# Second-tile layer-2 accumulation split and moved earlier in the schedule, with its PSUM home, its input waits and the output-turn step rearranged

A Trainium2 kernel in raw Bass, reviewed for correctness before it was run.

## The reference

~~~python
import numpy as np
import jax
import jax.numpy as jnp
def _softmax(x, axis=-1):
    return jax.nn.softmax(x, axis=axis)
def _gelu(x):
    return jax.nn.gelu(x, approximate=True)
def _silu(x):
    return jax.nn.silu(x)
def _sigmoid(x):
    return jax.nn.sigmoid(x)
def _layernorm(x, axis=-1, eps=1e-05):
    m = jnp.mean(x, axis=axis, keepdims=True)
    v = jnp.var(x, axis=axis, keepdims=True)
    return (x - m) / jnp.sqrt(v + eps)
def _scatter_add(tgt, idx, src, axis=0):
    return tgt.at[idx].add(src)
def _segment_sum(src, seg, n):
    return jax.ops.segment_sum(src, seg, n)
kernel_name = 'mk_dlrm_tower_d1_rec_r8_4334e6'
def setup_inputs(seed: int=0):
    np.random.seed(seed)
    _w = jnp.asarray
    def _rec_inputs():
        import jax
        import jax.numpy as jnp
        _tk = jax.random.key(seed)
        dense_ctx = jax.random.normal(jax.random.fold_in(_tk, 190), (512, 16), jnp.float32)
        ids = jnp.stack([jax.random.randint(jax.random.fold_in(_tk, 200 + f), (512,), 0, v, jnp.int32) for f, v in enumerate([125000, 12500, 12500, 1250, 12500, 1000, 12500, 1250, 1250, 12500, 1000, 12500, 1000, 1250, 12500, 1250, 1250, 1250, 1250, 12500, 1250, 1250, 1250, 1000, 1000, 1000, 1250])], axis=1)
        tbl_0 = 0.05 * jax.random.normal(jax.random.fold_in(_tk, 500 + 0), (125000, 128), jnp.float32)
        tbl_1 = 0.05 * jax.random.normal(jax.random.fold_in(_tk, 500 + 1), (12500, 128), jnp.float32)
        tbl_2 = 0.05 * jax.random.normal(jax.random.fold_in(_tk, 500 + 2), (12500, 128), jnp.float32)
        tbl_3 = 0.05 * jax.random.normal(jax.random.fold_in(_tk, 500 + 3), (1250, 128), jnp.float32)
        tbl_4 = 0.05 * jax.random.normal(jax.random.fold_in(_tk, 500 + 4), (12500, 128), jnp.float32)
        tbl_5 = 0.05 * jax.random.normal(jax.random.fold_in(_tk, 500 + 5), (1000, 128), jnp.float32)
        tbl_6 = 0.05 * jax.random.normal(jax.random.fold_in(_tk, 500 + 6), (12500, 128), jnp.float32)
        tbl_7 = 0.05 * jax.random.normal(jax.random.fold_in(_tk, 500 + 7), (1250, 128), jnp.float32)
        tbl_8 = 0.05 * jax.random.normal(jax.random.fold_in(_tk, 500 + 8), (1250, 128), jnp.float32)
        tbl_9 = 0.05 * jax.random.normal(jax.random.fold_in(_tk, 500 + 9), (12500, 128), jnp.float32)
        tbl_10 = 0.05 * jax.random.normal(jax.random.fold_in(_tk, 500 + 10), (1000, 128), jnp.float32)
        tbl_11 = 0.05 * jax.random.normal(jax.random.fold_in(_tk, 500 + 11), (12500, 128), jnp.float32)
        tbl_12 = 0.05 * jax.random.normal(jax.random.fold_in(_tk, 500 + 12), (1000, 128), jnp.float32)
        tbl_13 = 0.05 * jax.random.normal(jax.random.fold_in(_tk, 500 + 13), (1250, 128), jnp.float32)
        tbl_14 = 0.05 * jax.random.normal(jax.random.fold_in(_tk, 500 + 14), (12500, 128), jnp.float32)
        tbl_15 = 0.05 * jax.random.normal(jax.random.fold_in(_tk, 500 + 15), (1250, 128), jnp.float32)
        tbl_16 = 0.05 * jax.random.normal(jax.random.fold_in(_tk, 500 + 16), (1250, 128), jnp.float32)
        tbl_17 = 0.05 * jax.random.normal(jax.random.fold_in(_tk, 500 + 17), (1250, 128), jnp.float32)
        tbl_18 = 0.05 * jax.random.normal(jax.random.fold_in(_tk, 500 + 18), (1250, 128), jnp.float32)
        tbl_19 = 0.05 * jax.random.normal(jax.random.fold_in(_tk, 500 + 19), (12500, 128), jnp.float32)
        tbl_20 = 0.05 * jax.random.normal(jax.random.fold_in(_tk, 500 + 20), (1250, 128), jnp.float32)
        tbl_21 = 0.05 * jax.random.normal(jax.random.fold_in(_tk, 500 + 21), (1250, 128), jnp.float32)
        tbl_22 = 0.05 * jax.random.normal(jax.random.fold_in(_tk, 500 + 22), (1250, 128), jnp.float32)
        tbl_23 = 0.05 * jax.random.normal(jax.random.fold_in(_tk, 500 + 23), (1000, 128), jnp.float32)
        tbl_24 = 0.05 * jax.random.normal(jax.random.fold_in(_tk, 500 + 24), (1000, 128), jnp.float32)
        tbl_25 = 0.05 * jax.random.normal(jax.random.fold_in(_tk, 500 + 25), (1000, 128), jnp.float32)
        tbl_26 = 0.05 * jax.random.normal(jax.random.fold_in(_tk, 500 + 26), (1250, 128), jnp.float32)
        _rk = jax.random.fold_in(_tk, 7)
        W_top1 = 0.0521996 * jax.random.normal(jax.random.fold_in(_tk, 801), (367, 512), jnp.float32)
        W_top2 = 0.0441942 * jax.random.normal(jax.random.fold_in(_tk, 802), (512, 256), jnp.float32)
        W_top3 = 0.0625 * jax.random.normal(jax.random.fold_in(_tk, 803), (256, 1), jnp.float32)
        b_top1 = jnp.zeros((512,), jnp.float32)
        b_top2 = jnp.zeros((256,), jnp.float32)
        return (dense_ctx, ids, tbl_0, tbl_1, tbl_2, tbl_3, tbl_4, tbl_5, tbl_6, tbl_7, tbl_8, tbl_9, tbl_10, tbl_11, tbl_12, tbl_13, tbl_14, tbl_15, tbl_16, tbl_17, tbl_18, tbl_19, tbl_20, tbl_21, tbl_22, tbl_23, tbl_24, tbl_25, tbl_26, W_top1, b_top1, W_top2, b_top2, W_top3)
    dense_ctx, ids, tbl_0, tbl_1, tbl_2, tbl_3, tbl_4, tbl_5, tbl_6, tbl_7, tbl_8, tbl_9, tbl_10, tbl_11, tbl_12, tbl_13, tbl_14, tbl_15, tbl_16, tbl_17, tbl_18, tbl_19, tbl_20, tbl_21, tbl_22, tbl_23, tbl_24, tbl_25, tbl_26, W_top1, b_top1, W_top2, b_top2, W_top3 = _rec_inputs()
    def _L0_rec_setup():
        import jax, jax.numpy as jnp
        import numpy as np
        NUM_FEATURES = 27
        EMBED_DIM = 128
        BATCH = 4096
        key = jax.random.key(seed)
        inputs = jax.random.normal(key, (BATCH, NUM_FEATURES, EMBED_DIM), dtype=jnp.float32)
        return {'inputs': inputs}
    _L0_rec_all = _L0_rec_setup()
    _L0_rec_in = {k: v for k, v in _L0_rec_all.items() if k in ()}
    del _L0_rec_all
    return {'dense_ctx': dense_ctx, 'ids': ids, 'tbl_0': tbl_0, 'tbl_1': tbl_1, 'tbl_2': tbl_2, 'tbl_3': tbl_3, 'tbl_4': tbl_4, 'tbl_5': tbl_5, 'tbl_6': tbl_6, 'tbl_7': tbl_7, 'tbl_8': tbl_8, 'tbl_9': tbl_9, 'tbl_10': tbl_10, 'tbl_11': tbl_11, 'tbl_12': tbl_12, 'tbl_13': tbl_13, 'tbl_14': tbl_14, 'tbl_15': tbl_15, 'tbl_16': tbl_16, 'tbl_17': tbl_17, 'tbl_18': tbl_18, 'tbl_19': tbl_19, 'tbl_20': tbl_20, 'tbl_21': tbl_21, 'tbl_22': tbl_22, 'tbl_23': tbl_23, 'tbl_24': tbl_24, 'tbl_25': tbl_25, 'tbl_26': tbl_26, 'W_top1': W_top1, 'b_top1': b_top1, 'W_top2': W_top2, 'b_top2': b_top2, 'W_top3': W_top3}
def reference(dense_ctx, ids, tbl_0, tbl_1, tbl_2, tbl_3, tbl_4, tbl_5, tbl_6, tbl_7, tbl_8, tbl_9, tbl_10, tbl_11, tbl_12, tbl_13, tbl_14, tbl_15, tbl_16, tbl_17, tbl_18, tbl_19, tbl_20, tbl_21, tbl_22, tbl_23, tbl_24, tbl_25, tbl_26, W_top1, b_top1, W_top2, b_top2, W_top3):
    import jax
    import jax.numpy as jnp
    def _L0_rec_ref(inputs):
        import jax, jax.numpy as jnp
        import numpy as np
        NUM_FEATURES = 27
        EMBED_DIM = 128
        BATCH = 4096
        interactions = jnp.einsum('bnd,bmd->bnm', inputs, inputs)
        n = inputs.shape[1]
        i, j = jnp.triu_indices(n, k=1)
        return interactions[:, i, j]
    e = jnp.stack([tbl_0[ids[:, 0]], tbl_1[ids[:, 1]], tbl_2[ids[:, 2]], tbl_3[ids[:, 3]], tbl_4[ids[:, 4]], tbl_5[ids[:, 5]], tbl_6[ids[:, 6]], tbl_7[ids[:, 7]], tbl_8[ids[:, 8]], tbl_9[ids[:, 9]], tbl_10[ids[:, 10]], tbl_11[ids[:, 11]], tbl_12[ids[:, 12]], tbl_13[ids[:, 13]], tbl_14[ids[:, 14]], tbl_15[ids[:, 15]], tbl_16[ids[:, 16]], tbl_17[ids[:, 17]], tbl_18[ids[:, 18]], tbl_19[ids[:, 19]], tbl_20[ids[:, 20]], tbl_21[ids[:, 21]], tbl_22[ids[:, 22]], tbl_23[ids[:, 23]], tbl_24[ids[:, 24]], tbl_25[ids[:, 25]], tbl_26[ids[:, 26]]], axis=1)
    z = _L0_rec_ref(e)
    z = z.reshape(z.shape[0], -1)
    h = jnp.concatenate([z, dense_ctx], axis=1)
    h = jnp.maximum(h @ W_top1 + b_top1, 0.0)
    h = jnp.maximum(h @ W_top2 + b_top2, 0.0)
    y = h @ W_top3
    return y
_drawn_inputs = setup_inputs
def setup_inputs(seed=0):
    import zlib
    import numpy as np
    out = dict(_drawn_inputs(seed))
    spreads = {'b_top1': (0.0, 0.1), 'b_top2': (0.0, 0.1)}
    factors = {}
    for name, (base, spread) in spreads.items():
        noise = np.random.default_rng([zlib.crc32(name.encode()), seed]).standard_normal(out[name].shape)
        drawn = base * np.exp(spread * noise) if base else spread * noise
        out[name] = jnp.asarray(drawn.astype(out[name].dtype))
    for name, factor in factors.items():
        out[name] = (out[name] * factor).astype(out[name].dtype)
    return out
~~~

## The kernel before

This version passed the check below.

~~~python
import concourse.bass as bass
from concourse import mybir
from contextlib import ExitStack
def dlrm_tower(nc, dense_rows, ids, picked_ids, gathered_tables, picked_tables,
               w1_chunks, b1_cols, w2, b2_cols, b2_row, w3_cols, w3_row, out):
    fp32 = mybir.dt.float32
    fp32r = mybir.dt.float32r
    i32 = mybir.dt.int32
    ALU = mybir.AluOpType
    ACT = mybir.ActivationFunctionType
    P = 128
    FG = len(gathered_tables) - LATE
    FP, B = picked_ids.shape
    F = FG + FP
    D = gathered_tables[0].shape[1]
    T = B // P
    S = 2
    G = P // S
    H = 4 // S
    R = P // H
    Q = S * H
    GH = G // H
    QUADS = []
    TILE_QUADS = []
    for t in range(T):
        features = FG + (LATE if t == 0 else 0)
        QUADS += [(t, list(range(f, min(f + 4, features)))) for f in range(0, features, 4)]
        TILE_QUADS.append(len(QUADS))
    NQ = len(QUADS)
    def looked_up(k):
        return slice(P if k >= FP - LATE else 0, B)
    def how_many(k):
        return B - looked_up(k).start
    GB = 16 // S
    GU = 2 * GB
    U = GH // GU
    DN = dense_rows.shape[0]
    NC = len(CHUNKS)
    PAIR_ROWS = [sum(end - first for step, offset, first, end in chunk) for chunk in CHUNKS]
    DENSE_IN = 2
    DH = DN // DENSE_IN
    ROWS = [n + (DH if c < DENSE_IN else 0) for c, n in enumerate(PAIR_ROWS)]
    N1 = w2.shape[0] // P
    N2 = w2.shape[1] // P
    ORDER = [0, 2, 1, 3]
    V = P
    CH = [t.shape[0] // V for t in picked_tables]
    CM = max(CH)
    WARM_UP = 14
    BY_ACT = [2 if chunks == min(CH) and k > 0 else 3 for k, chunks in enumerate(CH)]
    HOT_SPLIT = 3
    TABLES = 3
    RING = 10
    DUE = [1, 2, 3, 4, 5, 6, 7, 8, 9]
    PROGRESS_AT = [0, 0, 0, 0, 1, 2, 3, 4, 5, 7, 8, 9, 10, 12, 13, 14, 15, 16, 17, 18, 20,
                   21, 22, 23, 24, 25, 26, 27, 28, 29, 30, 31, 32, 33, 34, 35, 36, 37, 38, 39, 40,
                   42, 43, 44, 45, 47, 48, 49, 51, 52, 53, 54, 56, 56, 58, 58, 60, 61, 62, 63, 64, 66]
    DURING_PICKS = len(DUE)
    BY_CHUNK = (0, T - 1)
    L1_SIGNALS = [0, N1, N1 + 2, N1 + 4]
    SP_READS = [(0, 1), (0, 1, 2), (0, 1, 2), (0,)]
    ACT_READS = [(2,), (), (), (1,)]
    POOL_READS = (2,)
    ctx = ExitStack()
    with ctx:
        def sb(name, shape, dt=fp32):
            return ctx.enter_context(nc.sbuf_tensor(name, shape, dt))
        def pb(name, shape, dt=fp32):
            return ctx.enter_context(nc.psum_tensor(name, shape, dt))
        def sem(name):
            return ctx.enter_context(nc.semaphore(name))
        ids_sb = sb("ids_sb", [P, T * FG + LATE], i32)
        pick_ids = sb("pick_ids", [V, TABLES, B], i32)
        row_int = sb("row_int", [V, 2, CM], i32)
        row_no = sb("row_no", [V, 2, CM])
        table = sb("table", [V, TABLES, CM, D])
        parts = sb("parts", [V, 2, 2, CM, D], fp32r)
        hot = sb("hot", [V, 2, CM, B], fp32r)
        ident = sb("ident", [P, P])
        rows = sb("rows", [P, RING, 4, D])
        ET = sb("ET", [P, T, G, F, S])
        gram = sb("gram", [P, 2, S, F, GH])
        zT = sb("zT", [P, T, NC, P])
        w1_sb = sb("w1_sb", [P, NC, N1 * P])
        w2_sb = sb("w2_sb", [P, N1, N2 * P])
        w3_sb = sb("w3_sb", [P, N2])
        b1_sb = sb("b1_sb", [P, N1])
        b2_sb = sb("b2_sb", [P, N2])
        h1 = sb("h1", [P, 2, N1, P])
        h2 = sb("h2", [P, N2, P])
        b2_rows = sb("b2_rows", [P, N2 * P])
        w3_rows = sb("w3_rows", [P, N2 * P])
        h2_rows = sb("h2_rows", [P, N2 * P])
        y_cols = sb("y_cols", [P, T - 1])
        y_rows = sb("y_rows", [T - 1, P])
        y_sb = table[0:1, 0, 0, 0:P]
        psT = pb("psT", [P, 2, 4, P])
        psG = pb("psG", [P, 2, 2, 512])
        psH = pb("psH", [P, 2, 4, P])
        def h1_psum(t, n):
            return psG[:, n // 2, n % 2, 0:P] if t in BY_CHUNK else psH[:, n // 2, n % 2, :]
        def h2_rows_psum(t):
            return (psT[:, t % 2, 0:2, :] if t else psH[:, 0, 2:4, :]).rearrange("p n s -> p (n s)")
        def last_h2_psum(n):
            return psH[:, n, 2, :]
        y_psum = psH[0:1, 0, 3, :]
        y_rows_psum = psT[0:T - 1, 1, 0, :]
        def picked_psum(k):
            if k == FP - 2:
                return psH[:, 0, 0:T - 1, :].rearrange("p t s -> p (t s)")
            return psG[:, 0, 0, 0:B - P] if k == FP - 1 else psG[:, k % 2, 0, :]
        psN = psH[:, 1, 0, 0:2 * CM].rearrange("p (x c) -> p x c", x=2)
        grams = nc.dram_tensor("pair_grams", (T, S, G, F * GH), fp32, kind="Internal").ap()
        ids_in = sem("ids_in")
        banks_zero = sem("banks_zero")
        ident_zero = sem("ident_zero")
        ident_ready = sem("ident_ready")
        w1_in = sem("w1_in")
        w2_in = sem("w2_in")
        small_in = sem("small_in")
        dense_in = sem("dense_in")
        gathered = [sem(f"gathered_{n}") for n in range(NQ)]
        pick_ids_in = [sem(f"pick_ids_in_{k}") for k in range(FP)]
        row_int_ready = sem("row_int_ready")
        row_no_ready = sem("row_no_ready")
        table_in = [sem(f"table_in_{k}") for k in range(FP)]
        distance_ready = sem("distance_ready")
        last_hot_ready = sem("last_hot_ready")
        hot_ready = sem("hot_ready")
        high_ready = sem("high_ready")
        first_half_ready = sem("first_half_ready")
        low_ready = sem("low_ready")
        filled = sem("filled")
        picked = sem("picked")
        progress = sem("progress")
        picked_out = sem("picked_out")
        et_dve = sem("et_dve")
        et_act = sem("et_act")
        multiplied = [sem(f"multiplied_{h}") for h in range(H)]
        gram_dve = sem("gram_dve")
        gram_act = sem("gram_act")
        gram_out = [sem(f"gram_out_{t}") for t in range(T)]
        chunk_in = [[sem(f"chunk_in_{t}_{c}") for c in range(NC)] for t in range(T)]
        l1_done = sem("l1_done")
        l2_done = sem("l2_done")
        l3_done = sem("l3_done")
        h1_dve = sem("h1_dve")
        h1_act = sem("h1_act")
        rows_added = sem("rows_added")
        y_cols_ready = sem("y_cols_ready")
        y_turned = sem("y_turned")
        y_rows_ready = sem("y_rows_ready")
        h2_dve = sem("h2_dve")
        h2_act = sem("h2_act")
        y_ready = sem("y_ready")
        out_done = sem("out_done")
        def write_gram(eng, t, s):
            eng.dma_start(grams[t, s, :, :], gram[s:P:S, t % 2, s, :, :].rearrange("q j g -> q (j g)")
                          ).then_inc(gram_out[t], 16)
        def wait_written(eng, t):
            eng.wait_ge(gram_out[t], 16 * S)
        def read_pairs(eng, t, c):
            r = 0
            for step, offset, first, end in CHUNKS[c]:
                n = end - first
                src = grams[t, :, :, :].rearrange("s (h i) x -> (s h) (i x)", h=H)
                src = src[:, 0:step * GH * end].rearrange("q (m k g) -> k m q g", k=step, g=GH)
                eng.dma_start(zT[r:r + n, t, c, :].rearrange("r (q g) -> r q g", q=Q),
                              src[offset, first:end, :, :]).then_inc(chunk_in[t][c], 16)
                r += n
        def row_number(k, c):
            return row_no[:, int(CH[k] != min(CH)), c:c + 1]
        BY_DVE = [n >= DURING_PICKS and n % 2 == 0 for n in range(NQ)]
        def wait_copied(eng, n):
            if sum(BY_DVE[:n]):
                eng.wait_ge(et_dve, sum(BY_DVE[:n]))
            if n - sum(BY_DVE[:n]):
                eng.wait_ge(et_act, n - sum(BY_DVE[:n]))
        def quad_views(n):
            t, fs = QUADS[n]
            return (ET[:, t, :, fs[0]:fs[-1] + 1, :],
                    psT[:, n % 2, 0:len(fs), :].rearrange("d f (s g) -> d g f s", s=S))
        def copied_by_dve(t):
            return U * (t + 1) + (1 if t == T - 1 else 0)
        def unit_pieces(m):
            if m < U * T - 1:
                return [(0, GB, psG[:, m % 2, 0, :]), (GB, GU, psG[:, m % 2, 1, :])]
            return [(0, GB, psG[:, 1, 0, :]), (GB, GB + GB // 2, psG[:, 1, 1, :]),
                    (GB + GB // 2, GU, psT[:, 1, :, :].rearrange("p f s -> p (f s)"))]
        def unit_views(m, piece):
            t, u = divmod(m, U)
            first, end, bank = unit_pieces(m)[piece]
            return (gram[:, t % 2, :, :, GU * u + first:GU * u + end].rearrange("p s j g -> p g j s"),
                    bank[:, 0:S * F * (end - first)].rearrange("p (g j s) -> p g j s", j=F, s=S))
        def units(t):
            return [("unit", U * t + u) for u in range(U)]
        def quads(a, b):
            return [("quad", n) for n in range(a, b)]
        steps = units(0) + [("write", 0), ("prepare", FP - 1), ("pick", FP - 2)] + quads(9, 10) + [("pick", FP - 1)]
        steps += quads(10, 12) + [("read", 0)] + units(1) + [("write", 1), ("layer1", 0)] + quads(12, 13)
        steps += [("layer2", 0)] + units(2) + [("write", 2)] + quads(13, 14) + [("layer1", 1)] + quads(14, 17)
        steps += units(3) + [("write", 3), ("layer1", 2), ("layer2", 1), ("layer2", 2), ("read", T - 1), ("turn", 0)]
        steps += [("chunk", 0), ("chunk", 1), ("chunk", 2), ("relu1", T - 1), ("last_layer2", 0), ("last_layer3", 0)]
        block = ctx.enter_context(nc.Block())
        @block.sync
        def _(sp):
            sp.dma_start(ids_sb[:, :], ids).then_inc(ids_in, 16)
            for k in range(FP):
                if k >= TABLES:
                    sp.wait_ge(hot_ready, 2 * (k - TABLES + 1))
                    sp.wait_ge(last_hot_ready, k - TABLES + 1)
                if k > 0:
                    sp.dma_start(pick_ids[:, k % TABLES, :], picked_ids[k].partition_broadcast(V)
                                 ).then_inc(pick_ids_in[k], 16)
                if k >= TABLES:
                    sp.wait_ge(low_ready, 2 * (k - TABLES + 1))
                sp.dma_start(table[:, k % TABLES, 0:CH[k], :],
                             picked_tables[k].rearrange("(p c) d -> p c d", c=CH[k])).then_inc(table_in[k], 16)
                if k == TABLES - 1:
                    for c in range(DENSE_IN):
                        sp.dma_start(zT[PAIR_ROWS[c]:ROWS[c], :, c, :],
                                     dense_rows[DH * c:DH * (c + 1), :].rearrange("k (t p) -> k t p", p=P)).then_inc(dense_in, 16)
                    sp.dma_start(b1_sb[:, :], b1_cols).then_inc(small_in, 16)
                    sp.dma_start(b2_sb[:, :], b2_cols).then_inc(small_in, 16)
                    sp.dma_start(w3_sb[:, :], w3_cols).then_inc(small_in, 16)
                    sp.dma_start(b2_rows[:, :], b2_row.partition_broadcast(P)).then_inc(small_in, 16)
                    sp.dma_start(w3_rows[:, :], w3_row.partition_broadcast(P)).then_inc(small_in, 16)
            sp.wait_ge(hot_ready, 2 * (FP - 1))
            sp.dma_start(w1_sb[:, :, :], w1_chunks).then_inc(w1_in, 16)
            for t in range(T):
                sp.wait_ge(gram_dve, copied_by_dve(t))
                sp.wait_ge(gram_act, U * (t + 1))
                write_gram(sp, t, 0)
                wait_written(sp, t)
                for c in SP_READS[t]:
                    read_pairs(sp, t, c)
                if t == 0:
                    sp.dma_start(w2_sb[:, :, :], w2.rearrange("(k p) n -> p k n", p=P)).then_inc(w2_in, 16)
            sp.wait_ge(y_rows_ready, 1)
            sp.dma_start(out[0:B - P, :].rearrange("(t p) o -> t (p o)", p=P), y_rows[:, :]).then_inc(out_done, 16)
            sp.wait_ge(y_ready, 1)
            sp.dma_start(out[B - P:B, :].rearrange("p o -> o p"), y_sb).then_inc(out_done, 16)
            sp.wait_ge(out_done, 32)
        @block.gpsimd
        def _(pool):
            pool.memset(ident[:, :], 0.0).then_inc(ident_zero, 1)
            pool.wait_ge(ident_zero, 1)
            pool.affine_select(out=ident[:, :], in_=ident[:, :], compare_op=ALU.not_equal, fill=1.0, base=0,
                               pattern=[[-1, P]], channel_multiplier=1).then_inc(ident_ready, 1)
            for x, chunks in enumerate((min(CH), max(CH))):
                pool.iota(row_int[:, x, :], pattern=[[1, CM]], base=0, channel_multiplier=chunks
                          ).then_inc(row_int_ready, 1)
            pool.wait_ge(row_int_ready, 2)
            pool.wait_ge(ids_in, 16)
            number = 0
            for n in range(NQ):
                t, fs = QUADS[n]
                if n >= RING:
                    pool.wait_ge(filled, n - RING + 1)
                for x, f in enumerate(fs):
                    if PROGRESS_AT[number] > 0:
                        pool.wait_ge(progress, PROGRESS_AT[number])
                    pool.indirect_dma_start(
                        out=rows[:, n % RING, x, :], out_offset=None, in_=gathered_tables[f],
                        in_offset=bass.IndirectOffsetOnAxis(ap=ids_sb[:, number:number + 1], axis=0),
                    ).then_inc(gathered[n], 16)
                    number += 1
            wait_written(pool, T - 1)
            for c in POOL_READS:
                read_pairs(pool, T - 1, c)
        @block.tensor
        def _(pe):
            def transposes(n):
                fs = QUADS[n][1]
                pe.wait_ge(gathered[n], 16 * len(fs))
                if n >= 2:
                    wait_copied(pe, n - 1)
                for x, f in enumerate(fs):
                    last = pe.transpose(psT[:, n % 2, x, :], rows[:, n % RING, x, :], ident[:, :])
                last.then_inc(filled, 1)
            def pick(k):
                if k == FP - 1:
                    pe.wait_ge(gram_dve, 1)
                elif k >= 2:
                    pe.wait_ge(picked_out, k - 1)
                for x, ready in enumerate((high_ready, low_ready)):
                    if k == 0 and x == 0:
                        pe.wait_ge(first_half_ready, 1)
                    elif x == 0:
                        pe.wait_ge(ready, k + 1)
                    for c in range(CH[k]):
                        if x == 1 and c in (0, CH[k] // 2):
                            pe.wait_ge(ready, 2 * k + (1 if c == 0 else 2))
                        if k == 0 and x == 0 and c == CH[k] // 2:
                            pe.wait_ge(high_ready, 1)
                        if x == 0:
                            if c in (0, HOT_SPLIT):
                                pe.wait_ge(hot_ready, 2 * k + (1 if c == 0 else 2))
                            elif c == CH[k] - BY_ACT[k]:
                                pe.wait_ge(last_hot_ready, k + 1)
                        last = pe.matmul(picked_psum(k), parts[:, k % 2, x, c, :], hot[:, k % 2, c, looked_up(k)],
                                         start=x == 0 and c == 0, stop=x == 1 and c == CH[k] - 1)
                        if c == CH[k] // 2 - 1 or c == CH[k] - 1 - x:
                            last.then_inc(progress, 1)
                last.then_inc(picked, 1)
            def product_unit(m):
                t, u = divmod(m, U)
                if u == 0:
                    wait_copied(pe, TILE_QUADS[t])
                if m == 0:
                    pe.wait_ge(picked_out, FP - LATE)
                    pe.wait_ge(banks_zero, 1)
                if m == U:
                    pe.wait_ge(picked_out, FP)
                for piece, (first, end, bank) in enumerate(unit_pieces(m)):
                    if m >= 2 and piece < 2:
                        pe.wait_ge(gram_act if piece else gram_dve, m - 1)
                    for x in range(end - first):
                        for h in range(H):
                            group = ET[:, t, GH * h + GU * u + first + x, :, :].rearrange("d f s -> d (f s)")
                            last = pe.matmul(bank[R * h:R * h + S * F, S * F * x:S * F * (x + 1)],
                                             group, group, start=True, stop=True)
                            if x == end - first - 1:
                                last.then_inc(multiplied[h], 1)
                            if x == GB // 2 - 1 and h == H - 1 and piece < 2 and end - first == GB:
                                last.then_inc(progress, 1)
            def layer1(t):
                for c in range(NC):
                    pe.wait_ge(chunk_in[t][c], 16 * len(CHUNKS[c]))
                if t == 1:
                    pe.wait_ge(rows_added, 1)
                if t == 2:
                    pe.wait_ge(h1_dve, 4)
                    pe.wait_ge(h1_act, 4)
                for n in range(N1):
                    for c in range(NC):
                        last = pe.matmul(h1_psum(t, n), w1_sb[0:ROWS[c], c, P * n:P * (n + 1)],
                                         zT[0:ROWS[c], t, c, :], start=c == 0, stop=c == NC - 1)
                        if c == 0:
                            last.then_inc(progress, 1)
                    if n % 2 == 1:
                        last.then_inc(l1_done, 1)
            def layer1_chunk(t, c):
                products = U * (T if t == T - 1 else 2)
                if c == 0 and t == 0:
                    pe.wait_ge(w1_in, 16)
                    pe.wait_ge(dense_in, 16 * DENSE_IN)
                pe.wait_ge(chunk_in[t][c], 16 * len(CHUNKS[c]))
                for n in ORDER if c == NC - 1 else range(N1):
                    if c == 0:
                        pe.wait_ge(gram_act if n % 2 else gram_dve, products - 1 + n // 2)
                    last = pe.matmul(h1_psum(t, n), w1_sb[0:ROWS[c], c, P * n:P * (n + 1)],
                                     zT[0:ROWS[c], t, c, :], start=c == 0, stop=c == NC - 1)
                    if c == NC - 1:
                        last.then_inc(l1_done, 1)
                    elif n == N1 - 1:
                        last.then_inc(progress, 1)
            def layer2_rows(t):
                if t == 0:
                    pe.wait_ge(w2_in, 16)
                if t == 1:
                    pe.wait_ge(gram_dve, copied_by_dve(T - 1))
                pe.wait_ge(h1_dve, 2 * (t + 1))
                for k in range(N1):
                    if k >= 2:
                        pe.wait_ge(h1_act, 2 * t + 1 + k % 2)
                    last = pe.matmul(h2_rows_psum(t), h1[:, t % 2, k, :], w2_sb[:, k, :], start=k == 0, stop=k == N1 - 1)
                    if k == N1 - 1:
                        last.then_inc(l2_done, 1)
                    elif k != 1:
                        last.then_inc(progress, 1)
            def last_layer2():
                for n in range(N2):
                    for k in ORDER:
                        if n == 0:
                            pe.wait_ge(h1_dve if k < 2 else h1_act, 2 * (T - 1) + 1 + k % 2)
                        last = pe.matmul(last_h2_psum(n), w2_sb[:, k, P * n:P * (n + 1)], h1[:, (T - 1) % 2, k, :],
                                         start=k == ORDER[0], stop=k == ORDER[-1])
                    last.then_inc(l2_done, 1)
            def last_layer3():
                for k in range(N2):
                    pe.wait_ge(h2_act if k else h2_dve, 1)
                    last = pe.matmul(y_psum, w3_sb[:, k:k + 1], h2[:, k, :], start=k == 0, stop=k == N2 - 1)
                last.then_inc(l3_done, 1)
            def turn_y():
                pe.wait_ge(y_cols_ready, T - 1)
                pe.transpose(y_rows_psum, y_cols[:, :], ident[:, :]).then_inc(y_turned, 1)
            pe.wait_ge(ident_ready, 1)
            for x in range(WARM_UP):
                pe.matmul(psH[:, 0, 0, :], ident[:, :], ident[:, :], start=True, stop=True)
            for x in range(FP - LATE):
                pick(x)
                for n in range(DURING_PICKS):
                    if DUE[n] == x:
                        transposes(n)
            for step, x in steps:
                if step == "pick":
                    pick(x)
                elif step == "unit":
                    product_unit(x)
                elif step == "quad":
                    transposes(x)
                elif step == "layer1" and x in BY_CHUNK:
                    for c in range(NC):
                        layer1_chunk(x, c)
                elif step == "layer1":
                    layer1(x)
                elif step == "layer2":
                    layer2_rows(x)
                elif step == "turn":
                    turn_y()
                elif step == "last_layer2":
                    last_layer2()
                elif step == "last_layer3":
                    pe.wait_ge(small_in, 80)
                    last_layer3()
                elif step == "chunk":
                    layer1_chunk(T - 1, x)
        @block.vector
        def _(dve):
            def quad_copy(n):
                if BY_DVE[n]:
                    dve.wait_ge(filled, n + 1)
                    dve.tensor_copy(*quad_views(n)).then_inc(et_dve, 1)
            def make_hot(k):
                dve.wait_ge(pick_ids_in[k], 16)
                if k >= 2:
                    dve.wait_ge(picked, k - 1)
                own = CH[k] - BY_ACT[k]
                for first, end in ((0, HOT_SPLIT), (HOT_SPLIT, own)):
                    shape = [V, end - first, how_many(k)]
                    numbers = psN[:, int(CH[k] != min(CH)), first:end]
                    dve.tensor_tensor(hot[:, k % 2, first:end, looked_up(k)], pick_ids[:, k % TABLES, looked_up(k)].unsqueeze(1).to_broadcast(shape),
                                      numbers.unsqueeze(2).to_broadcast(shape), ALU.is_equal).then_inc(hot_ready, 1)
            def split_low(k):
                dve.wait_ge(high_ready, k + 1)
                half = CH[k] // 2
                for first, end in ((0, half), (half, CH[k])):
                    dve.tensor_tensor(parts[:, k % 2, 1, first:end, :], table[:, k % TABLES, first:end, :],
                                      parts[:, k % 2, 0, first:end, :], ALU.subtract).then_inc(low_ready, 1)
            def unit_copies(m):
                if m // U >= 2:
                    wait_written(dve, m // U - 2)
                for h in range(H):
                    dve.wait_ge(multiplied[h], 2 * m + 1)
                dve.tensor_copy(*unit_views(m, 0)).then_inc(gram_dve, 1)
                if m == U * T - 1:
                    for h in range(H):
                        dve.wait_ge(multiplied[h], 2 * m + 3)
                    dve.tensor_copy(*unit_views(m, 2)).then_inc(gram_dve, 1)
            def relu1(t):
                for n in range(2):
                    dve.wait_ge(l1_done, L1_SIGNALS[t] + 1 + (2 * n if t in BY_CHUNK else 0))
                    dve.tensor_scalar(h1[:, t % 2, n, :], h1_psum(t, n), b1_sb[:, n:n + 1], 0.0, ALU.add, ALU.max
                                      ).then_inc(h1_dve, 1)
            def finish_rows(t):
                dve.wait_ge(l2_done, t + 1)
                if t > 0:
                    dve.wait_ge(y_cols_ready, t)
                dve.tensor_tensor(h2_rows[:, :], h2_rows_psum(t), b2_rows[:, :], ALU.add).then_inc(rows_added, 1)
                dve.wait_ge(rows_added, t + 1)
                dve.scalar_tensor_tensor(h2_rows[:, :], h2_rows[:, :], 0.0, w3_rows[:, :], ALU.max, ALU.mult,
                                         accum_out=y_cols[:, t:t + 1]).then_inc(y_cols_ready, 1)
            def take_rows():
                dve.wait_ge(y_turned, 1)
                dve.tensor_copy(y_rows[:, :], y_rows_psum).then_inc(y_rows_ready, 1)
            def last_relu2():
                dve.wait_ge(l2_done, T)
                dve.tensor_scalar(h2[:, 0, :], last_h2_psum(0), b2_sb[:, 0:1], 0.0, ALU.add, ALU.max).then_inc(h2_dve, 1)
            def take_y():
                dve.wait_ge(l3_done, 1)
                dve.tensor_copy(y_sb, y_psum).then_inc(y_ready, 1)
            dve.memset(psG[:, :, 1, :], 0.0).then_inc(banks_zero, 1)
            dve.wait_ge(row_no_ready, 2)
            for k in range(FP - 1):
                make_hot(k)
                split_low(k)
            dve.wait_ge(small_in, 80)
            for step, x in steps:
                if step == "prepare":
                    make_hot(x)
                    split_low(x)
                elif step == "unit":
                    unit_copies(x)
                elif step == "quad":
                    quad_copy(x)
                elif step in ("layer1", "relu1"):
                    relu1(x)
                elif step == "layer2":
                    finish_rows(x)
                elif step == "turn":
                    take_rows()
                elif step == "last_layer2":
                    last_relu2()
                elif step == "last_layer3":
                    take_y()
        @block.scalar
        def _(act):
            def quad_copy(n):
                if not BY_DVE[n]:
                    act.wait_ge(filled, n + 1)
                    act.copy(*quad_views(n)).then_inc(et_act, 1)
            def pick_copy(k):
                act.wait_ge(picked, k + 1)
                tiles = how_many(k) // P
                act.copy(ET[:, T - tiles:T, :, F - 1 - k, :], picked_psum(k).rearrange("d (t s g) -> d t g s", t=tiles, s=S)
                         ).then_inc(picked_out, 1)
            def split_high(k):
                act.wait_ge(table_in[k], 16)
                if k >= 2:
                    act.wait_ge(picked, k - 1)
                half = CH[k] // 2
                if k == 0:
                    act.copy(parts[:, k % 2, 0, 0:half, :], table[:, k % TABLES, 0:half, :]).then_inc(first_half_ready, 1)
                    act.copy(parts[:, k % 2, 0, half:CH[k], :], table[:, k % TABLES, half:CH[k], :]).then_inc(high_ready, 1)
                else:
                    act.copy(parts[:, k % 2, 0, 0:CH[k], :], table[:, k % TABLES, 0:CH[k], :]).then_inc(high_ready, 1)
            def make_last_hot(k, first=0, end=None):
                act.wait_ge(pick_ids_in[k], 16)
                for c in range(CH[k] - BY_ACT[k], CH[k])[first:end]:
                    act.activation(hot[:, k % 2, c, looked_up(k)], pick_ids[:, k % TABLES, looked_up(k)], ACT.Abs, bias=row_number(k, c),
                                   scale=-1.0).then_inc(distance_ready, 1)
            def finish_last_hot(k):
                act.wait_ge(distance_ready, sum(BY_ACT[:k + 1]))
                last = hot[:, k % 2, CH[k] - BY_ACT[k]:CH[k], looked_up(k)]
                act.activation(last, last, ACT.Relu, bias=1.0, scale=-1.0).then_inc(last_hot_ready, 1)
            def unit_copies(m):
                if m // U >= 2:
                    wait_written(act, m // U - 2)
                for h in range(H):
                    act.wait_ge(multiplied[h], 2 * m + 2)
                act.copy(*unit_views(m, 1)).then_inc(gram_act, 1)
            def write_half(t):
                act.wait_ge(gram_dve, copied_by_dve(t))
                act.wait_ge(gram_act, U * (t + 1))
                write_gram(act, t, 1)
            def read_half(t):
                wait_written(act, t)
                for c in ACT_READS[t]:
                    read_pairs(act, t, c)
            def relu1(t):
                for n in range(2, 4):
                    act.wait_ge(l1_done, L1_SIGNALS[t] + 2 + (2 * (n - 2) if t in BY_CHUNK else 0))
                    act.activation(h1[:, t % 2, n, :], h1_psum(t, n), ACT.Relu, bias=b1_sb[:, n:n + 1]).then_inc(h1_act, 1)
            def last_relu2():
                act.wait_ge(l2_done, T + 1)
                act.activation(h2[:, 1, :], last_h2_psum(1), ACT.Relu, bias=b2_sb[:, 1:2]).then_inc(h2_act, 1)
            act.dma_start(pick_ids[:, 0, :], picked_ids[0].partition_broadcast(V)).then_inc(pick_ids_in[0], 16)
            act.wait_ge(row_int_ready, 2)
            act.copy(row_no[:, :, :], row_int[:, :, :]).then_inc(row_no_ready, 1)
            act.copy(psN, row_int[:, :, :]).then_inc(row_no_ready, 1)
            act.wait_ge(row_no_ready, 2)
            make_last_hot(0, 0, 2)
            split_high(0)
            make_last_hot(0, 2)
            finish_last_hot(0)
            for x in range(FP - LATE):
                split_high(x + 1)
                make_last_hot(x + 1)
                if x + 1 < FP - LATE:
                    finish_last_hot(x + 1)
                pick_copy(x)
                if x + 1 == FP - LATE:
                    finish_last_hot(x + 1)
                for n in range(DURING_PICKS):
                    if DUE[n] == x:
                        quad_copy(n)
            split_high(FP - 1)
            act.wait_ge(small_in, 80)
            for step, x in steps:
                if step == "prepare":
                    make_last_hot(x)
                elif step == "pick":
                    pick_copy(x)
                    if x + 1 < FP:
                        finish_last_hot(x + 1)
                elif step == "unit":
                    unit_copies(x)
                elif step == "quad":
                    quad_copy(x)
                elif step == "write":
                    write_half(x)
                elif step == "read":
                    read_half(x)
                elif step in ("layer1", "relu1"):
                    relu1(x)
                elif step == "last_layer2":
                    last_relu2()
def feature_order(sizes, picked):
    by_size = sorted(range(len(sizes)), key=lambda f: (-sizes[f], f))
    gather, pick = by_size[:-picked], by_size[-picked:]
    return gather, pick[::-1]
def chunk_rows(features, n_dense):
    n = len(features)
    def pair(i, j):
        a, b = sorted((features[i], features[j]))
        return a * n - a * (a + 1) // 2 + b - a - 1
    chunks = [[pair(*divmod(step * m + offset, n)) for step, offset, first, end in chunk for m in range(first, end)]
              for chunk in CHUNKS]
    for c in range(2):
        chunks[c] += [n * (n - 1) // 2 + x for x in range(n_dense // 2 * c, n_dense // 2 * (c + 1))]
    return [c + [-1] * (128 - len(c)) for c in chunks]
PICKED = 12
LATE = 2
CHUNKS = [[(7, 1, 0, 104), (28, 7, 0, 13)], [(7, 2, 0, 104), (28, 7, 13, 26)], [(7, 3, 0, 104), (28, 14, 0, 13)]]
def kernel(**inputs):
    import numpy as np
    import concourse.bacc as bacc
    from concourse.bass_utils import run_bass_kernel_spmd
    def columns(v):
        return np.ascontiguousarray(np.asarray(v).reshape(-1, 128).T)
    ids = np.asarray(inputs["ids"])
    n_dense = inputs["dense_ctx"].shape[1]
    gather, pick = feature_order([inputs[f"tbl_{f}"].shape[0] for f in range(ids.shape[1])], PICKED)
    w1 = np.asarray(inputs["W_top1"])
    w1_chunks = np.zeros((128, len(CHUNKS), w1.shape[1]), w1.dtype)
    for c, chunk in enumerate(chunk_rows(gather + pick[::-1], n_dense)):
        for p, row in enumerate(chunk):
            if row >= 0:
                w1_chunks[p, c] = w1[row]
    gathered = gather + pick[:-1 - LATE:-1]
    arrays = {
        "in_dense": np.ascontiguousarray(np.asarray(inputs["dense_ctx"]).T),
        "in_ids": np.ascontiguousarray(np.concatenate([ids[:128, gathered]] + [ids[b:b + 128, gather] for b in range(128, len(ids), 128)], 1)),
        "in_picked_ids": np.ascontiguousarray(ids[:, pick].T),
        "in_w1": w1_chunks,
        "in_b1": columns(inputs["b_top1"]),
        "in_w2": np.ascontiguousarray(inputs["W_top2"]),
        "in_b2": columns(inputs["b_top2"]),
        "in_b2_row": np.ascontiguousarray(np.asarray(inputs["b_top2"]).reshape(-1)),
        "in_w3": columns(inputs["W_top3"]),
        "in_w3_row": np.ascontiguousarray(np.asarray(inputs["W_top3"]).reshape(-1)),
    }
    for f in gather + pick:
        table = np.asarray(inputs[f"tbl_{f}"])
        if f in pick:
            table = np.concatenate([table, np.zeros((-len(table) % 128, table.shape[1]), table.dtype)])
        arrays[f"in_tbl_{f}"] = np.ascontiguousarray(table)
    nc = bacc.Bacc("TRN2", target_bir_lowering=False, num_devices=1)
    aps = {name: nc.dram_tensor(name, a.shape, mybir.dt.from_np(a.dtype), kind="ExternalInput").ap()
           for name, a in arrays.items()}
    out = nc.dram_tensor("out_y", (ids.shape[0], 1), mybir.dt.float32, kind="ExternalOutput").ap()
    dlrm_tower(nc, aps["in_dense"], aps["in_ids"], aps["in_picked_ids"],
               [aps[f"in_tbl_{f}"] for f in gathered], [aps[f"in_tbl_{f}"] for f in pick],
               aps["in_w1"], aps["in_b1"], aps["in_w2"], aps["in_b2"], aps["in_b2_row"], aps["in_w3"], aps["in_w3_row"], out)
    r = run_bass_kernel_spmd(nc, [arrays], core_ids=[0])
    return r.results[0]["out_y"]
~~~

## The change

The change fills TensorE time during the last gathered quads. Layer 2 of batch tile 1 no longer waits behind layer 1 of tile 2: its first two contractions run before quad 16 and the other two right after it. Its accumulator moves from `psT` bank 1 to the columns of `psH` bank 0 that tile 0 used, so the transposes can keep cycling `psT`. Each contraction now waits only for the piece of `h1` that it reads, and the turn of the row outputs moves behind the first chunk of the last tile's layer 1.

~~~diff
--- before.py
+++ after.py
@@ -99,9 +99,9 @@
         psH = pb("psH", [P, 2, 4, P])
         def h1_psum(t, n):
             return psG[:, n // 2, n % 2, 0:P] if t in BY_CHUNK else psH[:, n // 2, n % 2, :]
         def h2_rows_psum(t):
-            return (psT[:, t % 2, 0:2, :] if t else psH[:, 0, 2:4, :]).rearrange("p n s -> p (n s)")
+            return (psT[:, 0, 0:2, :] if t == 2 else psH[:, 0, 2:4, :]).rearrange("p n s -> p (n s)")
         def last_h2_psum(n):
             return psH[:, n, 2, :]
         y_psum = psH[0:1, 0, 3, :]
         y_rows_psum = psT[0:T - 1, 1, 0, :]
@@ -197,11 +197,11 @@
         def quads(a, b):
             return [("quad", n) for n in range(a, b)]
         steps = units(0) + [("write", 0), ("prepare", FP - 1), ("pick", FP - 2)] + quads(9, 10) + [("pick", FP - 1)]
         steps += quads(10, 12) + [("read", 0)] + units(1) + [("write", 1), ("layer1", 0)] + quads(12, 13)
-        steps += [("layer2", 0)] + units(2) + [("write", 2)] + quads(13, 14) + [("layer1", 1)] + quads(14, 17)
-        steps += units(3) + [("write", 3), ("layer1", 2), ("layer2", 1), ("layer2", 2), ("read", T - 1), ("turn", 0)]
-        steps += [("chunk", 0), ("chunk", 1), ("chunk", 2), ("relu1", T - 1), ("last_layer2", 0), ("last_layer3", 0)]
+        steps += [("layer2", 0)] + units(2) + [("write", 2)] + quads(13, 14) + [("layer1", 1)] + quads(14, 16) + [("layer2_start", 1)] + quads(16, 17) + [("layer2", 1)]
+        steps += units(3) + [("write", 3), ("layer1", 2), ("layer2", 2), ("read", T - 1)]
+        steps += [("chunk", 0), ("turn", 0), ("chunk", 1), ("chunk", 2), ("relu1", T - 1), ("last_layer2", 0), ("last_layer3", 0)]
         block = ctx.enter_context(nc.Block())
         @block.sync
         def _(sp):
             sp.dma_start(ids_sb[:, :], ids).then_inc(ids_in, 16)
@@ -329,10 +329,9 @@
                     pe.wait_ge(chunk_in[t][c], 16 * len(CHUNKS[c]))
                 if t == 1:
                     pe.wait_ge(rows_added, 1)
                 if t == 2:
-                    pe.wait_ge(h1_dve, 4)
-                    pe.wait_ge(h1_act, 4)
+                    pe.wait_ge(rows_added, 2)
                 for n in range(N1):
                     for c in range(NC):
                         last = pe.matmul(h1_psum(t, n), w1_sb[0:ROWS[c], c, P * n:P * (n + 1)],
                                          zT[0:ROWS[c], t, c, :], start=c == 0, stop=c == NC - 1)
@@ -354,16 +353,17 @@
                     if c == NC - 1:
                         last.then_inc(l1_done, 1)
                     elif n == N1 - 1:
                         last.then_inc(progress, 1)
-            def layer2_rows(t):
+            def layer2_rows(t, inputs):
                 if t == 0:
                     pe.wait_ge(w2_in, 16)
-                if t == 1:
+                if t == 2:
                     pe.wait_ge(gram_dve, copied_by_dve(T - 1))
-                pe.wait_ge(h1_dve, 2 * (t + 1))
-                for k in range(N1):
-                    if k >= 2:
+                for k in inputs:
+                    if k in (0, 1):
+                        pe.wait_ge(h1_dve, 2 * t + 1 + k % 2)
+                    else:
                         pe.wait_ge(h1_act, 2 * t + 1 + k % 2)
                     last = pe.matmul(h2_rows_psum(t), h1[:, t % 2, k, :], w2_sb[:, k, :], start=k == 0, stop=k == N1 - 1)
                     if k == N1 - 1:
                         last.then_inc(l2_done, 1)
@@ -404,10 +404,12 @@
                     for c in range(NC):
                         layer1_chunk(x, c)
                 elif step == "layer1":
                     layer1(x)
+                elif step == "layer2_start":
+                    layer2_rows(x, range(N1 // 2))
                 elif step == "layer2":
-                    layer2_rows(x)
+                    layer2_rows(x, range(N1 // 2 if x == 1 else 0, N1))
                 elif step == "turn":
                     turn_y()
                 elif step == "last_layer2":
                     last_layer2()
~~~

## The check

The check is the build for the chip, then a run in the instruction-level simulator with its race detector on. The run must end, and the outputs must be finite and agree with the reference within bounds. The ways it can end:

A. it passes
B. a data race: two accesses to the same memory (SBUF, PSUM or DRAM) that nothing orders, a PSUM bank conflict among them
C. a semaphore race: a wait that different increments can meet, or an increment or clear that is not ordered with a wait and can change what the wait sees
D. deadlock or hang: instructions wait on each other for ever, whether the build finds the cycle, the simulator stops, or the run times out
E. NaN or inf turns up in an output or on the way
F. wrong values: finite, but they differ from the reference by more than the check allows
G. a read of memory that was never written or still holds another tile's data, or an access out of bounds
H. the build refuses the kernel: no space, an operand or instruction that the hardware rules do not allow, or a check of the builder such as low-precision accumulation
I. the chip stops the program with an error

## The review, before the run

Constants: T=4, N1=4, N2=2, U=2, NQ=17, FP=12. Each `psT[:, i]`, `psH[:, i]` and `psG[:, i, j]` is one 2 KiB bank.

**`psH` bank 0 in tile 1 (least trusted).**
- `layer1(1)` puts n=0 and n=1 in `psH[:, 0, 0, :]` and `psH[:, 0, 1, :]`, both in bank 0. It raises `l1_done` to 5 only after the pair.
- VectorE's `relu1(1)` then reads n=0 (`h1_dve` becomes 3) and n=1 (`h1_dve` becomes 4), both from that bank.
- `h2_rows_psum(1)` is now `psH[:, 0, 2:4, :]`, also bank 0.
- `layer2_rows(1, range(2))` waits `pe.wait_ge(h1_dve, 2 * t + 1 + k % 2)`. For k=0 that is 3, so only the n=0 relu is known to be finished.
- The k=0 matmul therefore writes bank 0, on all 128 partitions, with the VectorE read of `psH[:, 0, 1, :]` not ordered before it. The wait for 4 comes at k=1, one matmul late.
- The old code waited `h1_dve >= 2 * (t + 1)` = 4 before any k, and its tile 1 accumulator was in `psT`.

Other edges that might order the two:
- `transposes(14)` needs `et_dve >= 2, et_act >= 11`. `transposes(15)` needs `et_dve >= 2, et_act >= 12`.
- The second `et_dve` count is quad 12 and the twelfth `et_act` count is quad 13. Both copies precede `relu1(1)` on their engines.
- `gathered[14]` and `gathered[15]` come from Pool, which in its gather loop waits only on `progress` and `filled`, both raised by TensorE.
- Quad 14's VectorE copy follows the relu, but it is awaited only by quad 16, after the k=0 matmul.

No edge closes the gap. The columns are disjoint, so values are not at risk by address. However, the Trainium skill's page "PSUM — Partial Sum Buffer" says that a TensorE write and a VectorE read in one bank and quadrant collide even at different columns, and tells authors to guard by bank. The rest of this kernel does so: `layer1(1)` waits for `rows_added` although its columns differ from those being read.

Six matmuls and seven transposes lie between the signal and the k=0 matmul, so real overlap is unlikely. A detector that judges by ordering would still report it.

**Other layer-2 tiles.** Tile 0 reads `h1` made from `psG` and writes `psH`. Tile 2 reads `h1` made from `psH` and writes `psT` bank 0. The weaker k=0 wait shares no bank there.

**`layer1(2)` reuse of `psH`.** `rows_added >= 2` covers VectorE's reads of bank 0, the relus included by program order. Bank 1's ScalarE reads are covered by `h1_act >= 3` and `>= 4` at k=2 and k=3 of `layer2(1)`. Dropping the old waits is safe.

**`psT`.** Quad 16's copy out of bank 0 is awaited at unit 6 by `wait_copied(pe, 17)`, before `layer2(2)`. Bank 1, holding the last unit's third piece, is covered by `gram_dve >= 9` in `layer2(2)`, which precedes `turn_y`.

**Split accumulation.** k=0 starts the group and k=3 stops it. Between the halves only quad 16 runs, in `psT` bank 0, so no start flag clears the partial sum. `l2_done` rises once, at k=3.

**`h1`, `h2_rows`, `y_cols`.** `relu1(2)` and `relu1(3)` overwrite halves only after a later `l1_done`, behind the earlier layer 2 on TensorE. `finish_rows` keeps its `y_cols_ready` wait.

**Deadlock.** VectorE runs `finish_rows(1)` before the units of tile 3, so `rows_added >= 2` is reachable. ScalarE's relus precede quad 15. `progress` reaches 68 after `layer1(1)`, above the largest wait of 66, and the moved increments only come earlier. Chunk 0 of tile 3 does not depend on the turn.

**Shapes and numerics.** The operands, order of sums and dtypes are those of the old layer 2. All of the accumulator is written by the k=0 start matmul.

Chances: A 22%, B 71%, C 1%, D 2%, E 0.5%, F 1.5%, G 1%, H 0.5%, I 0.5%.

Forecast: B.

## The result

The version failed with a data race.

~~~text
PsumBankConflict: PSUM bank conflict (core 0): PE WRITE(psH) and the earlier DVE READ(psH) both use PSUM bank 6, partitions 0-31, and nothing orders them: the earlier instruction is DVE instruction #63 and engine PE is only synchronized with DVE instructions through #62. Two engines may not access one 2048-byte PSUM bank within the same 32-partition quadrant at the same time, reads included and whether or not their bytes overlap (here partitions 0-127 on DVE and 0-127 on PE): the bank is one single-ported RAM per partition and the hardware does not arbitrate. On trn2 the NEFF runs to completion and NRT reports TRAINIUM_NC_ERROR_TYPE_PSUM_COLLISION (NRT_EXEC_COMPLETED_WITH_ERR, code 1004), a colliding read can return corrupted data and a colliding Activation or DVE write is mostly dropped; measured for every pairing of a PE write, an Activation read or write and a DVE read or write in one block, clean across quadrants and across banks. Order the two with a semaphore wait, or put them on different banks. (neuron-cc's scheduler fences such pairs, in a pass concourse does not run; Tile serializes the accesses to each PSUM bank.)
Prior Instruction I-1348 : DVE TensorScalarPtr wait:S[l1_done]>=5 out=[dt.float32@h1_set+640:[[1024, 128], [1, 128]]] in=[dt.float32@psH_set+128:[[1024, 128], [1, 128]], dt.float32@b1_sb_set+1:[[4, 128], [1, 1]], 0] op0=AluOpType.add reverse0=False op1=AluOpType.max reverse1=False apply_transpose=False is_tensor_scalar_addr=False is_scalar_tensor_tensor=False is_tensor_tensor_scan=False negate_second_output=False  update:S[h1_dve]++1
Current Instruction I-1080 :  PE Matmult wait:S[h1_dve]>=3 out=[dt.float32@psH_set+256:[[1024, 128], [1, 256]]] in=[dt.float32@w2_sb_set:[[1024, 128], [1, 256]], dt.float32@h1_set+512:[[1024, 128], [1, 128]]] start_tensor_calc=True stop_tensor_calc=False tile_size=(128, 128) tile_position=(0, 0)  update:S[progress]++1
~~~

## The repair

A later version passed the same check. Against the failing version:

~~~diff
--- before.py
+++ after.py
@@ -359,10 +359,9 @@
                     pe.wait_ge(w2_in, 16)
                 if t == 2:
                     pe.wait_ge(gram_dve, copied_by_dve(T - 1))
+                pe.wait_ge(h1_dve, 2 * (t + 1))
                 for k in inputs:
-                    if k in (0, 1):
-                        pe.wait_ge(h1_dve, 2 * t + 1 + k % 2)
-                    else:
+                    if k >= 2:
                         pe.wait_ge(h1_act, 2 * t + 1 + k % 2)
                     last = pe.matmul(h2_rows_psum(t), h1[:, t % 2, k, :], w2_sb[:, k, :], start=k == 0, stop=k == N1 - 1)
                     if k == N1 - 1:
~~~

## Why

**The fault.** Three lines meet:
- `return (psT[:, 0, 0:2, :] if t == 2 else psH[:, 0, 2:4, :]).rearrange("p n s -> p (n s)")` moves tile 1's layer-2 accumulator from `psT` into `psH[:, 0]`.
- `h1_psum` already places tile 1's layer-1 results for n=0 and n=1 in `psH[:, 0, 0, :]` and `psH[:, 0, 1, :]`, the same 2 KiB bank.
- `pe.wait_ge(h1_dve, 2 * t + 1 + k % 2)` lets the k=0 matmul go once its own input `h1[:, 1, 0, :]` exists.

The old line waited `2 * (t + 1)` = 4 before any k. The new one waits 2·1+1+0 = 3 for k=0. Two counts of `h1_dve` come from tile 0 and the third from tile 1's n=0 relu. The n=1 relu gives the fourth count, and TensorE asks for 4 only at k=1, after k=0 has been issued.

**The message.**
- The VectorE instruction waits `S[l1_done]>=5`, which is `L1_SIGNALS[1] + 1`, so it belongs to `relu1(1)`. It reads `psH_set+128`, that is `psH[:, 0, 1, :]`, and writes `h1_set+640` = 512 + 128, that is `h1[:, 1, 1, :]`. It is the n=1 relu.
- The TensorE instruction waits `S[h1_dve]>=3`, reads `h1_set+512` and writes 256 columns from `psH_set+256`, with `start_tensor_calc=True`. It is k=0 of tile 1.
- Allocation order `psT` (2 banks), `psG` (4), `psH` (2) makes `psH[:, 0]` bank 6 when counted from zero.
- "only synchronized with DVE instructions through #62" fits the third count coming from the relu just before #63.

The transposes between `layer1(1)` and this matmul do not help. Quads 14 and 15 need at most `et_dve >= 2` and `et_act >= 12`, which are reached by copies issued before `relu1(1)`.

**The repair.** `pe.wait_ge(h1_dve, 2 * (t + 1))` stands again in front of the loop. For tile 1 it is 4, so both of `relu1(1)`'s VectorE reads of bank 6 are complete before layer 2's first write there. This adds the missing order, so it is a cure and does not merely silence the check.

Folding the two branches into `if k >= 2:` removes the per-k VectorE waits, which the line above now covers. In the second call for tile 1 the restored wait is already met.

For tiles 0 and 2 the stronger wait is not what the fault needed. Tile 0's relus read `psG` while its accumulator is in `psH`, and tile 2's read `psH` while its accumulator is in `psT`.

The new bank, the split into two halves, the moved `turn`, and `rows_added` in `layer1(2)` all stayed, and the repaired version passed. None of them needed changing once the wait was restored.

**Not settled.** No run shows timing. The failure is the lack of an order, not an observed overlap of the two accesses. Keeping the weak wait with the accumulator in another bank was not run.

## On a chip

It can do harm. The Trainium skill's page "PSUM — Partial Sum Buffer" gives a TensorE write against a VectorE read in one bank and quadrant as `PSUM_COLLISION` even at disjoint columns, with status 1004 and mostly wrong data for the reader, here tile 1's `h1` for n=1. Whether the two would overlap depends on whether TensorE reaches k=0 before the n=1 relu has ended, which nothing shown measures.

## The review in hindsight

The review forecast B and named the exact pair. The deciding step was "For k=0 that is 3, so only the n=0 relu is known to be finished.", set beside the new accumulator address in the same bank. It then closed the other possible orders by counting `et_dve` and `et_act` for the transposes in between, which is what turned a suspicion into a finding. It also did not let disjoint columns excuse the pair.

One count is wrong. It says "Six matmuls and seven transposes lie between the signal and the k=0 matmul", but quads 14 and 15 hold four features each, so there are eight transposes. This does not touch the verdict. Its inference there that "real overlap is unlikely" rests on no timing shown: if TensorE is blocked on the third count, it is released just as the n=1 relu is next on VectorE.

## What to carry to other kernels

When an accumulator moves to another PSUM bank, list every VectorE and ScalarE read or write of that whole bank, other columns included, and check that each one, on each engine, is ordered against the new matmuls, the first write among them. A wait narrowed to the one operand a matmul reads may drop an order that the old, wider wait also gave to the output's bank. Work out the count for the first trip of the loop: a sufficient wait on the second trip comes after the first write has been issued.
